# A change to a kernel

A Trainium2 kernel in raw Bass. Each change is traced through the code before it is run; then its result is given, and at the end why.

## The inputs

From the reference program:

~~~python
kernel_name = 'mk_flamingo_gated_d1_seqx_r4_1c551d'
~~~

The reference program's inputs, by name, type and shape:

~~~text
x: float32 [32, 128, 256]
ctx_768: float32 [32, 128, 192]
g_xattn: float32 [1]
g_ffn: float32 [1]
L0_xattn_Wq: float32 [256, 1024]
L0_xattn_Wk: float32 [192, 1024]
L0_xattn_Wv: float32 [192, 1024]
L0_xattn_Wo: float32 [1024, 256]
L0_xattn_bo: float32 [256]
L0_ffn_gate_w: float32 [8, 256]
L0_ffn_fc1_w: float32 [8, 1024, 256]
L0_ffn_fc1_b: float32 [8, 1, 1024]
L0_ffn_fc2_w: float32 [8, 1024, 256]
L0_ffn_fc2_b: float32 [8, 1, 256]
~~~

## The kernel

This version passes the check below. Parts that the changes do not touch are left out, as marked.

~~~python
import concourse.bass as bass
from concourse import mybir
from contextlib import ExitStack
P = 128
B, S, D, DE = 32, 128, 256, 192
HEADS, DH = 16, 64
INNER = HEADS * DH
E, H = 8, 1024
N = B * S
CAP = 2 * ((N + E - 1) // E)
EPS = 1e-5
SCALE = 1.0 / 8.0
GB = 4
NG = B // GB
TOK = GB * S
NP = HEADS // 2
DK = D // P
# ... lines 18 to 20 left out
EH = CAP // P
W = D + 2
# ... lines 23 to 25 left out
LINE_UP = 64 // 4
def pass_gate(eng, sem):
    eng.sem_inc(sem, 1)
class Route:
    def __init__(self, sb, tag, nb, u32):
        self.nb = nb
        self.logits, self.top, self.topi = sb(f"logits{tag}", [P, nb, E]), sb(f"top{tag}", [P, nb, E]), sb(f"topi{tag}", [P, nb, E], u32)
        self.choice, self.gdiff = sb(f"choice{tag}", [P, 2, nb]), sb(f"gdiff{tag}", [P, nb])
        self.mask, self.before = sb(f"mask{tag}", [P, 2, nb + 1, E]), sb(f"before{tag}", [P, 2, nb + 1, E])
        self.place, self.loc = sb(f"place{tag}", [P, 3, nb, E]), sb(f"loc{tag}", [P, 3, nb])
        self.late, self.slot = sb(f"late{tag}", [P, 2, nb]), sb(f"slot{tag}", [P, 2, nb])
        self.slots = sb(f"slots{tag}", [P, 2, nb], u32)
class Steps:
    def __init__(self, eng, sem):
        self.eng, self.sem, self.base, self.n = eng, sem, 0, 0
    def mark(self, ins):
        ins.then_inc(self.sem, 1)
        self.n += 1
        return self.n
    def after(self, n=None):
        self.eng.wait_ge(self.sem, self.base + (self.n if n is None else n))
    def enter(self, base):
        self.base, self.n = base, 0
# ... lines 49 to 55 stand in the diff
    g, j = divmod(u, NP)
    if g == 0:
        return ["GC"] if j == 5 else []
    return MISC.get(j, [])
def gated_block(nc, x, ctxT, g_x, g_f, wq, wk, wv, wo, bo, gateT, fc1T, fc1b, fc2, fc2b, out):
    f32 = mybir.dt.float32
    disp = nc.dram_tensor("disp", [E * CAP, W], f32, kind="Internal").ap()
    weights = nc.dram_tensor("weights", [2, 2, TOK, P], f32, kind="Internal").ap()
    x_v = x.rearrange("b p d -> p b d")
    out_v = out.rearrange("b p d -> p b d")
    out_rows = out.rearrange("b p d -> (b p) d")
    with ExitStack() as keep:
        def sem(name):
            return keep.enter_context(nc.semaphore(name))
        fixed = keep.enter_context(nc.sbuf_tensor("fixed", [P, W + 2], f32))
        blank, tanh_g = fixed[:, 0:W], fixed[:, W:W + 2]
        taken = keep.enter_context(nc.sbuf_tensor("taken", [P, 2, 2, E], f32))
        ident = keep.enter_context(nc.sbuf_tensor("ident", [P, P], f32))
        first = keep.enter_context(nc.sbuf_tensor("first", [P, E, EH], f32))
        keep.enter_context(nc.sbuf_tensor("round_up", [P, ROUND_UP], f32))
        w1_raw = keep.enter_context(nc.sbuf_tensor("w1_raw", [P, DK, H], f32))
        w2_raw = keep.enter_context(nc.sbuf_tensor("w2_raw", [P, HK, D], f32))
        w1_split = [keep.enter_context(nc.sbuf_tensor(f"w1_split{n}", [P, DK, H], mybir.dt.float32r)) for n in range(2)]
        w2_split = [keep.enter_context(nc.sbuf_tensor(f"w2_split{n}", [P, HK, D], mybir.dt.float32r)) for n in range(2)]
        s_e0_lo = sem("e0_lo")
        shared = (s_e0_lo, first, blank, taken, tanh_g, ident, w1_raw, w2_raw, w1_split, w2_split)
        block = keep.enter_context(nc.Block())
        with ExitStack() as ctx:
            attention(nc, ctx, block, sem, x_v, out_v, disp, weights, ctxT, g_x, g_f, wq, wk, wv, wo, bo, gateT, fc1T, fc2, shared)
        with ExitStack() as ctx:
            experts(nc, ctx, block, sem, out_rows, disp, fc1T, fc1b, fc2, fc2b, shared)
# ... lines 87 to 96 left out
def attention(nc, ctx, block, sem, x_v, out_v, disp, weights, ctxT, g_x, g_f, wq, wk, wv, wo, bo, gateT, fc1T, fc2, shared):
# ... lines 98 to 101 left out
    s_e0_lo, first, blank, taken, tanh_g, ident, w1_raw, w2_raw, w1_split, w2_split = shared
    (wq_h, wq_l), (wo_h, wo_l) = w1_split, w2_split
    blocks = [w1_raw[:, par, :].rearrange("p (h t) -> p h t", h=2) for par in range(2)]
# ... lines 105 to 109 left out
    xT_h, xT_l = sb("xT_h", [P, DK, TOK], f32r), sb("xT_l", [P, DK, TOK], f32r)
    c_h, c_l, c_d, c_t = ([sb(f"{n}{par}", [P, TOK], f32r) for par in range(2)] for n in ("c_h", "c_l", "c_d", "c_t"))
    c_raw = sb("c_raw", [P, 2, TOK])
# ... lines 113 to 115 left out
    rows = sb("rows", [P, 3, GB, D])
    xn, xr, x1 = (rows[:, n] for n in range(3))
    flat_rows = rows.rearrange("p a b d -> p a (b d)")
    q_sb, k_sb = sb("q_sb", [P, TOK]), [sb(f"k_sb{par}", [P, TOK]) for par in range(2)]
    pT = sb("pT", [P, 2, TOK])
    sb("line_up", [P, LINE_UP])
    aT_h, aT_l = sb("aT_h", [P, NP, TOK], f32r), sb("aT_l", [P, NP, TOK], f32r)
    packed = sb("packed", [P, GB, W])
    flat_packed = packed.rearrange("p b w -> p (b w)")
    packed_last = [c_raw.rearrange("p a t -> p (a t)")[:, 0:2 * W].rearrange("p (b w) -> p b w", b=2), packed[:, 0:2, :]]
    wv_raw, wk_raw = [work[:, 0:INNER], flat_rows[:, 1]], [flat_rows[:, 2], flat_packed[:, 0:INNER]]
    tri, ones, iota = (sb(n, [P, P]) for n in ("tri", "ones", "iota"))
    bias_o = sb("bias_o", [P, D])
# ... lines 129 to 144 left out
    def ps(name):
        return ctx.enter_context(nc.psum_tensor(name, [P, TOK], f32))
    key_bank, value_bank, query_bank, out_bank = ps("key_bank"), ps("value_bank"), ps("query_bank"), ps("out_bank")
    score = [ps("score0"), ps("score1")]
    probT = [ps("probT0"), ps("probT1")]
    (
        s_consts, s_wo_in, s_c_in, s_x_in, s_xr_in, s_small_in, s_w_hi,
        s_w_lo, s_tanh, s_bias_o, s_blank, s_q_ready, s_k_ready, s_v_ready, s_s_ready, s_pt_ready,
        s_av_ready, s_o_ready, s_xt_ready, s_lg_ready, s_pr_ready, s_packed, s_f_ready, s_at_hi,
        s_f_hi, s_q_done, s_k_done, s_v_done, s_pt_done0, s_pt_done1, s_at_split, s_f_split, s_negmax,
        s_exp, s_p_ready, s_o_done, s_xa_done, s_xb_done, s_lg_done, s_pr_done, s_first_done, s_stats1,
        s_rstd1, s_xn_ready, s_stats2, s_rstd2, s_xn2_ready, s_mask_ready, s_gdiff, s_gexp,
        s_slot_ready, s_blank_out, s_disp, s_disp_done, s_c_ready, s_xr_ready, s_x1_out, s_w_rest,
        s_dve_self, s_pool_self, s_dve_gate, s_pool_gate, s_e0_in, s_c0_hi, s_e0_hi, s_gc_ready, s_gc_done,
        s_shift, s_shift2, s_before, s_lt_ready, s_lt_done, s_second, s_minus_mean, s_pair_in, s_beat, s_probs_out,
    ) = (sem("a_" + name) for name in (
        "consts", "wo_in", "c_in", "x_in", "xr_in", "small_in", "w_hi",
        "w_lo", "tanh", "bias_o", "blank", "q_ready", "k_ready", "v_ready", "s_ready", "pt_ready",
        "av_ready", "o_ready", "xt_ready", "lg_ready", "pr_ready", "packed", "f_ready", "at_hi",
        "f_hi", "q_done", "k_done", "v_done", "pt_done0", "pt_done1", "at_split", "f_split", "negmax",
        "exp", "p_ready", "o_done", "xa_done", "xb_done", "lg_done", "pr_done", "first_done", "stats1",
        "rstd1", "xn_ready", "stats2", "rstd2", "xn2_ready", "mask_ready", "gdiff", "gexp",
        "slot_ready", "blank_out", "disp", "disp_done", "c_ready", "xr_ready", "x1_out", "w_rest",
        "dve_self", "pool_self", "dve_gate", "pool_gate", "e0_in", "c0_hi", "e0_hi", "gc_ready", "gc_done",
# ... lines 169 to 175 stand in the diff
            "O0": (s_o_done, 2 * g - 1), "O1": (s_o_done, 2 * g), "XA": (s_xa_done, g), "XB": (s_xb_done, g),
            "LT": (s_lt_done, g), "LX": (s_lg_done, g), "PR": (s_pr_done, g), "GC": (s_gc_done, 1),
        }[kind]
    def query_bank_free(u):
        kinds = misc_of(u - 1) if u else []
        return misc_done(kinds[0], (u - 1) // NP) if kinds else (s_q_done, u)
    def last_bank(b):
        return (query_bank, value_bank, score[0], score[1])[b]
    def attended_bank(w):
        return key_bank if w == STEPS - 1 else out_bank
    @block.sync
    def _(sp):
        def load_x(g, dst, done_sem):
            sp.dma_start(rows[:, dst], x_v[:, bass.ds(g * GB, GB), :]).then_inc(done_sem, 16)
        def load_ctx(g):
            cols = bass.ds(g * TOK, TOK)
            sp.dma_start(c_raw[:, 0, :], ctxT[0:P, cols]).then_inc(s_c_in, 16)
            sp.dma_start(c_raw[0:R2, 1, :], ctxT[P:DE, cols]).then_inc(s_c_in, 16)
            sp.dma_start(c_raw[R2:P, 1, :], ctxT[P:DE, cols]).then_inc(s_c_in, 16)
        load_x(0, 0, s_x_in)
        load_ctx(0)
        def load_kv(w, dst, half, done_sem):
            cols = slice(half * HALF, (half + 1) * HALF)
# ... lines 199 to 201 left out
        for half in range(2):
            cols = slice(half * HALF, (half + 1) * HALF)
            load_kv(wv, wv_raw[half], half, s_wv_in[half])
            if half == 0:
                sp.dma_start(w1_raw[:, :, 0:P], wq[:, 0:P].rearrange("(k p) n -> p k n", p=P)).then_inc(s_pair_in, 16)
                sp.dma_start(wk_raw[0][:, 0:P], wk[0:P, 0:P]).then_inc(s_pair_in, 16)
                sp.dma_start(wk_raw[0][0:R2, HALF:HALF + P], wk[P:DE, 0:P]).then_inc(s_pair_in, 16)
                sp.dma_start(wk_raw[0][R2:P, HALF:HALF + P], wk[P:DE, 0:P]).then_inc(s_pair_in, 16)
                pair_cols = slice(P, HALF)
                sp.dma_start(w1_raw[:, :, pair_cols], wq[:, pair_cols].rearrange("(k p) n -> p k n", p=P)).then_inc(s_wq_in[0], 16)
                sp.dma_start(wk_raw[0][:, P:HALF], wk[0:P, pair_cols]).then_inc(s_wk_in[0], 16)
                sp.dma_start(wk_raw[0][0:R2, HALF + P:INNER], wk[P:DE, pair_cols]).then_inc(s_wk_in[0], 16)
                sp.dma_start(wk_raw[0][R2:P, HALF + P:INNER], wk[P:DE, pair_cols]).then_inc(s_wk_in[0], 16)
            else:
                sp.dma_start(w1_raw[:, :, cols], wq[:, cols].rearrange("(k p) n -> p k n", p=P)).then_inc(s_wq_in[1], 16)
                load_kv(wk, wk_raw[1], 1, s_wk_in[1])
        for k, (src, n) in enumerate(((g_x, 0), (g_f, 1))):
            sp.dma_start(tanh_g[:, n:n + 1], src.rearrange("(o n) -> o n", o=1).to_broadcast([P, 1])).then_inc(s_small_in, 16)
        sp.dma_start(bias_o[:, :], bo.rearrange("(o n) -> o n", o=1).to_broadcast([P, D])).then_inc(s_small_in, 16)
        sp.dma_start(gate_sb[:, :, :], gateT.rearrange("(k p) e -> p k e", p=P)).then_inc(s_small_in, 16)
        sp.dma_start(w2_raw[:, :, :], wo.rearrange("(j p) n -> p j n", p=P)).then_inc(s_wo_in, 16)
        def bounce(w):
            for hh in range(2):
                sp.wait_ge(s_p_ready, 2 * w + hh + 1)
                if w > 1:
                    sp.wait_ge((s_pt_done0, s_pt_done1)[hh], w - 1)
                sp.dma_start(weights[w % 2, hh].rearrange("(b p) k -> p b k", p=P),
# ... lines 229 to 239 stand in the diff
                sp.wait_ge(s_w_lo, 3)
# ... lines 241 to 269 stand in the diff
        sp.wait_ge(s_c_ready, 1)
        load_ctx(1)
        for u in range(STEPS):
            step(u)
        for done in (s_pt_done0, s_pt_done1):
            sp.wait_ge(done, BOUNCED)
        load_first_layer(sp, fc1T, 0, w1_raw, s_e0_in)
        store(NG - 1, NG + 1)
        sp.wait_ge(s_x1_out, 16 * NG)
        sp.wait_ge(s_disp_done, NG + 1)
        sp.wait_ge(s_x_in, 16 * NG)
        sp.wait_ge(s_c_in, 48 * NG)
    @block.gpsimd
    def _(pool):
        me = Steps(pool, s_pool_self)
        me.mark(nc.gpsimd.memset(ident[:, :], 0.0))
        me.mark(nc.gpsimd.memset(tri[:, :], 1.0))
        nc.gpsimd.memset(ones[:, :], 1.0)
        nc.gpsimd.memset(lower_half[:, :], 0.0)
        nc.gpsimd.memset(mhalf[:, :], -0.5)
        for r in (route, *halves):
            nc.gpsimd.memset(r.mask[:, :, :, :], 0.0)
            nc.gpsimd.memset(r.before[:, :, :, :], 0.0)
# ... lines 293 to 303 left out
        nc.gpsimd.memset(blank[:, 0:D], 0.0)
        nc.gpsimd.memset(blank[:, D:D + 1], float(N))
        nc.gpsimd.memset(blank[:, D + 1:W], 0.0).then_inc(s_blank, 1)
        me.mark(nc.gpsimd.iota(token[:, :], pattern=[[P, GB]], base=-TOK, channel_multiplier=1,
                               allow_small_or_imprecise_dtypes=True))
        me.after()
        pool.sem_inc(s_consts, 1)
        def copy(out_, in_):
            return nc.gpsimd.tensor_scalar(out_, in_, 1.0, 0.0, ALU.mult, ALU.add)
        def rstd(var_mv, var, r, ready, value, out_sem, b=slice(0, GB)):
# ... lines 314 to 333 left out
        def split(pieces):
# ... lines 335 to 343 left out
            pool.sem_inc(s_w_rest, 1)
        cols, whole = slice(HALF, INNER), slice(0, P)
        pool.wait_ge(s_w_lo, 4)
        pool.wait_ge(s_wv_in[1], 48)
        split([(wv_h[:, cols], wv_l[:, cols], wv_raw[1][:, 0:HALF], whole), (wv_d[:, cols], wv_e[:, cols], wv_raw[1][:, HALF:INNER], slice(R2, P))])
# ... lines 349 to 351 left out
        split([(wk_h[:, cols], wk_l[:, cols], wk_raw[1][:, 0:HALF], whole), (wk_d[:, cols], wk_e[:, cols], wk_raw[1][:, HALF:INNER], slice(0, R2))])
        pool.wait_ge(s_wo_in, 16)
        split([(wo_h[:, j, :], wo_l[:, j, :], w2_raw[:, j, :], whole) for j in range(NP)])
        def add_bias(g):
            pool.wait_ge(s_xr_in, 16 * g)
# ... lines 357 to 360 left out
        def next_tokens():
            pass_gate(pool, s_pool_gate)
            me.mark(nc.gpsimd.tensor_scalar(token[:, :], token[:, :], float(TOK), None, ALU.add))
            me.after()
            pass_gate(pool, s_pool_gate)
        def row_ready(n):
            pool.wait_ge(s_xn2_ready, n)
            pool.wait_ge(s_gexp, n)
            pool.wait_ge(s_slot_ready, n)
            pool.wait_ge(s_packed, n)
            pass_gate(pool, s_pool_gate)
        def scatter(slots, rows_, j, b, landed=s_disp):
            pool.indirect_dma_start(
                out=disp[:, :], out_offset=bass.IndirectOffsetOnAxis(ap=slots[:, j, b:b + 1], axis=0),
                in_=rows_[:, b, :], in_offset=None, bounds_check=E * CAP - 1, oob_is_err=False).then_inc(landed, 16)
        def prepare(g):
            pool.wait_ge(s_disp_done, g)
            next_tokens()
            copy(packed[:, :, D], token[:, :]).then_inc(s_packed, 1)
            row_ready(g)
        def scatter_alone(g, j):
            for b in range(GB):
                pool.wait_ge(s_disp, 16 * (2 * GB * (g - 1) + GB * j + b))
                scatter(route.slots, packed, j, b)
        def scatter_last_but_one(g):
            for j in range(2):
                pool.wait_ge(s_disp, 16 * (2 * GB * (g - 1) + GB * j))
                for b in range(GB):
# ... lines 389 to 395 stand in the diff
        def iteration(g, has_prev, has_next):
            if has_prev:
                add_bias(g)
            if g > 1:
                prepare(g - 1)
                scatter_alone(g - 1, 0)
            if g == 0:
                split_ctx(1)
            if has_next:
                rstd(mv1, var1, rstd1, s_stats1, g + 2, s_rstd1)
            if g > 1:
                scatter_alone(g - 1, 1)
                dispatched(g - 1)
            if has_prev:
                rstd(mv2, var2, rstd2, s_stats2, g, s_rstd2)
            if g == 1:
                dispatched(0)
            if g < NG - 2:
                pool.wait_ge(s_k_ready, NP * (g + 1))
                pool.wait_ge(s_v_ready, NP * (g + 1))
                split_ctx(g + 2)
            if g == NG - 1:
                add_bias(NG)
                prepare(g)
                scatter_last_but_one(g)
        def finish():
            next_tokens()
            copy(packed_last[0][:, :, D], token[:, 0:2]).then_inc(s_packed, 1)
            rstd(mv2, var2, rstd2, s_stats2, NG, s_rstd2, slice(0, 2))
            dispatched(NG - 1)
            copy(packed_last[1][:, :, D], token[:, 2:4]).then_inc(s_packed, 1)
            for h in range(2):
# ... lines 428 to 430 left out
                pool.sem_inc(s_beat, 1)
                if h == 0:
                    rstd(mv2, var2, rstd2, s_stats2, NG + 1, s_rstd2, slice(2, 4))
# ... lines 434 to 437 left out
                pool.sem_inc(s_beat, 1)
            pool.wait_ge(s_disp, 16 * (2 * GB * NG - 2))
            pool.sem_inc(s_disp_done, 1)
# ... lines 441 to 445 left out
    def _(pe):
        mm = nc.tensor.matmul
        pe.wait_ge(s_consts, 1)
        def query(u):
            c = slice((u % NP) * P, (u % NP + 1) * P)
            pe.wait_ge(*query_bank_free(u))
            if u % NP == 0:
                pe.wait_ge(s_f_split, 2 * (u // NP) + 2)
# ... lines 454 to 457 left out
            if u == NP // 2:
# ... lines 459 to 464 left out
        def keys_main(i):
            g, j = divmod(i, NP)
            c = slice(j * P, (j + 1) * P)
# ... lines 468 to 473 left out
            if i == NP // 2:
# ... lines 475 to 481 left out
        def keys_rest(i):
            g, j = divmod(i, NP)
            c = slice(j * P, (j + 1) * P)
            mm(key_bank[:, :], wk_e[0:R2, c], c_d[g % 2][0:R2, :], start=False, stop=True).then_inc(s_k_ready, 1)
        def values_main(bank, i):
            g, n = divmod(i, NP)
            b, half = n % GB, n // GB
            cols, keys = slice(half * HALF, (half + 1) * HALF), slice(b * P, (b + 1) * P)
# ... lines 490 to 497 left out
        def values_rest(bank, i):
            g, n = divmod(i, NP)
            b, half = n % GB, n // GB
            cols, keys = slice(half * HALF, (half + 1) * HALF), slice(b * P, (b + 1) * P)
# ... lines 502 to 506 left out
        def transpose_probs(w):
            for hh in range(2):
                pe.wait_ge(s_p_ready, 2 * w + hh + 1)
                pe.wait_ge((s_pt_done0, s_pt_done1)[hh], w)
# ... lines 511 to 513 left out
        def weigh_values(w):
            g, j = divmod(w, NP)
            bank = attended_bank(w)
            pe.wait_ge(s_v_done, NP * g + GB * (j // GB + 1))
            pe.wait_ge(s_pt_done0, w + 1)
            pe.wait_ge(s_pt_done1, w + 1)
            for b in range(GB):
                for hh in range(2):
                    cols = slice((j % 4) * P + hh * DH, (j % 4) * P + (hh + 1) * DH)
                    last = mm(bank[hh * DH:(hh + 1) * DH, b * P:(b + 1) * P], v_sb[:, j // 4, b, cols],
                              pT[:, hh, b * P:(b + 1) * P], start=True, stop=True)
            last.then_inc(s_av_ready, 1)
        def scores(u):
# ... lines 527 to 529 left out
            for b in range(GB):
                for hh in range(2):
                    r, t = slice(hh * DH, (hh + 1) * DH), slice(b * P, (b + 1) * P)
# ... lines 533 to 535 left out
        def project_out(bank, g, b0):
# ... lines 537 to 540 left out
            for i in range(2):
                o, t = bank[:, i * D:(i + 1) * D], slice((b0 + i) * P, (b0 + i + 1) * P)
                for j in range(NP):
                    if i == 0 and j == NP - 1:
# ... lines 545 to 547 left out
                    last = mm(o, aT_l[:, j, t], wo_h[:, j, :], start=False, stop=(j == NP - 1))
# ... lines 549 to 555 left out
        def misc(kind, bank, g):
            if kind in ("O0", "O1"):
                project_out(bank, g, 0 if kind == "O0" else 2)
            elif kind in ("XA", "XB"):
                pe.wait_ge(s_o_done, 2 * g)
# ... lines 561 to 588 left out
        def project_pairs(pairs, batches):
            for j in pairs:
                pe.wait_ge(s_at_split, STEPS - NP + j + 1)
                for b in batches:
                    o, t = last_bank(b)[:, 0:D], slice(b * P, (b + 1) * P)
                    mm(o, aT_h[:, j, t], wo_h[:, j, :], start=(j == 0), stop=False)
                    mm(o, aT_h[:, j, t], wo_l[:, j, :], start=False, stop=False)
                    last = mm(o, aT_l[:, j, t], wo_h[:, j, :], start=False, stop=(j == NP - 1))
                    if j == NP - 1 and b % 2 == 1:
                        last.then_inc(s_o_ready, 1)
        def step(u):
# ... lines 600 to 613 left out
            if kinds:
                pe.wait_ge(s_q_done, u + 1)
                misc(kinds[0], query_bank, u // NP)
            if kinds[1:]:
                pe.wait_ge(s_at_split, w)
                misc(kinds[1], out_bank, u // NP)
            if u % NP == NP - 1 and u + 1 < STEPS:
                pe.wait_ge(s_xn_ready, u // NP + 2)
# ... lines 622 to 631 left out
            if w >= 0:
                if kinds[1:]:
                    pe.wait_ge(*misc_done(kinds[1], u // NP))
# ... lines 635 to 637 left out
        def wait_warm(bank, count):
            keep_warm(nc, bank, wk_h[:, 0:P], wk_h[:, 0:TOK], count)
        def finish():
            def transpose_x1(half):
                pe.wait_ge(s_o_done, 2 * NG - 1 + half)
                pe.wait_ge((s_pt_done0, s_pt_done1)[half], 8 * NG)
# ... lines 644 to 699 left out
    def _(act):
# ... lines 701 to 712 left out
        high(wk_h[:, 0:P], wk_raw[0][:, 0:P])
        high(wk_d[:, 0:P], wk_raw[0][:, HALF:HALF + P]).then_inc(s_w_hi, 1)
        for k in range(DK):
            act.wait_ge(s_f_ready, k + 1)
            high(xT_h[:, k, :], (query_bank, out_bank)[k][:, :]).then_inc(s_f_hi, 1)
        act.wait_ge(s_wq_in[0], 16)
        high(wq_h[:, :, P:HALF], w1_raw[:, :, P:HALF]).then_inc(s_w_hi, 1)
        act.wait_ge(s_wk_in[0], 48)
        high(wk_h[:, P:HALF], wk_raw[0][:, P:HALF])
        high(wk_d[:, P:HALF], wk_raw[0][:, HALF + P:INNER]).then_inc(s_w_hi, 1)
        act.wait_ge(s_v_ready, 1)
        high(v_sb[:, 0, 0, :], value_bank[:, :]).then_inc(s_v_done, 1)
        def normalise_x1(batches, dst, ready, n):
            act.wait_ge(ready, n)
            for i, b in enumerate(batches):
                last = nc.scalar.activation(dst[:, i, 0:D], x1[:, b, :], ACT.Identity, bias=shift2[:, b:b + 1], scale=rstd2[:, b:b + 1])
            return last
        def gates():
            act.wait_ge(s_small_in, 64)
            nc.scalar.activation(tanh_g[:, :], tanh_g[:, :], ACT.Tanh).then_inc(s_tanh, 1)
        def attention_high(w):
            act.wait_ge(s_av_ready, w + 1)
            high(aT_h[:, w % NP, :], attended_bank(w)[:, :]).then_inc(s_at_hi, 1)
# ... lines 736 to 742 stand in the diff
                c = hh * GB + b
                last = nc.scalar.activation(probs[w % 2][:, c, :], score[hh][:, b * P:(b + 1) * P], ACT.Exp,
                                            bias=negmax[:, w % 2, c:c + 1], accum_out=sums[:, w % 2, c:c + 1])
            last.then_inc(s_exp, 1)
        def keys_out(i):
            act.wait_ge(s_k_ready, i + 1)
            high(k_sb[i % 2][:, :], key_bank[:, :]).then_inc(s_k_done, 1)
        def values_out(i):
            g, n = divmod(i, NP)
            act.wait_ge(s_v_ready, i + 1)
            if g > 0 and n % GB == 0:
                act.wait_ge(s_av_ready, NP * (g - 1) + GB * (n // GB + 1))
            high(v_sb[:, n // GB, n % GB, :], value_bank[:, :]).then_inc(s_v_done, 1)
        def step(u):
            g, kinds = u // NP, misc_of(u)
            if u > 0:
                exponentials(u - 1, 0)
            if u > 3:
                attention_high(u - 4)
            if u > 0:
                exponentials(u - 1, 1)
            act.wait_ge(s_q_ready, u + 1)
            high(q_sb[:, :], query_bank[:, :], SCALE).then_inc(s_q_done, 1)
            if "XA" in kinds:
                act.wait_ge(s_xt_ready, 2 * g - 1)
                high(xn2T[:, 0, :], query_bank[:, :]).then_inc(s_xa_done, 1)
            if "LT" in kinds:
                act.wait_ge(s_lt_ready, g)
                high(logitsT[:, :], query_bank[:, 0:P]).then_inc(s_lt_done, 1)
            if "PR" in kinds:
                act.wait_ge(s_gdiff, g)
                act.wait_ge(s_disp_done, g)
                nc.scalar.activation(packed[:, :, D + 1], route.gdiff[:, :], ACT.Exp).then_inc(s_gexp, 1)
            if g > 1 and u % NP == 0:
                normalise_x1((2, 3), packed[:, 2:4], s_shift2, g - 1).then_inc(s_xn2_ready, 1)
            if u % NP == NP - 1 and g < NG - 1:
                for k in range(DK):
                    act.wait_ge(s_f_ready, 2 * g + 3 + k)
                    high(xT_h[:, k, :], probT[k][:, :]).then_inc(s_f_hi, 1)
            if u == 0:
                keys_out(0)
            if u + 1 < STEPS:
                keys_out(u + 1)
            if u + V_AHEAD < STEPS:
                values_out(u + V_AHEAD)
            if "PR" in kinds:
# ... lines 789 to 794 stand in the diff
            attention_high(STEPS - 3)
            exponentials(STEPS - 1, 1)
            normalise_x1((2, 3), packed[:, 2:4], s_shift2, NG - 1).then_inc(s_xn2_ready, 1)
            attention_high(STEPS - 2)
            attention_high(STEPS - 1)
            act.wait_ge(s_e0_in, 32)
            for k in range(DK):
                high(wq_h[:, k, :], w1_raw[:, k, :]).then_inc(s_e0_hi, 1)
            for half in range(2):
                act.wait_ge(s_xt_ready, 2 * (NG - 1) + 1 + half)
                high(xn2T[:, :, half * 2 * P:(half + 1) * 2 * P],
                     probT[half][:, :].rearrange("p (k t) -> p k t", k=DK)).then_inc(s_xa_done, 1)
                if half == 1:
                    act.wait_ge(s_o_ready, 2 * NG)
                    high(wo_h[:, :, :], w2_raw[:, :, :]).then_inc(s_e0_hi, 1)
                normalise_x1((2 * half, 2 * half + 1), packed_last[half], s_shift2, NG + half).then_inc(s_xn2_ready, 1)
                act.wait_ge(s_gdiff, NG + half)
                nc.scalar.activation(packed_last[half][:, :, D + 1], halves[half].gdiff[:, :], ACT.Exp).then_inc(s_gexp, 1)
        for u in range(STEPS):
            step(u)
        finish()
    @block.vector
    def _(dve):
        me = Steps(dve, s_dve_self)
        V = nc.vector
# ... lines 820 to 867 left out
        def route_masks(r, n):
# ... lines 869 to 879 left out
            V.tensor_tensor(r.mask[:, :, 0:r.nb, :], iota[:, 0:E].unsqueeze(1).unsqueeze(1).to_broadcast([P, 2, r.nb, E]),
                            r.choice[:, :, :].unsqueeze(3).to_broadcast([P, 2, r.nb, E]), ALU.is_equal).then_inc(s_mask_ready, 1)
            V.tensor_scalar(r.slot[:, 0, :], r.choice[:, 0, :], float(CAP), None, ALU.mult)
            V.tensor_scalar(r.slot[:, 1, :], r.choice[:, 1, :], float(CAP), float(CAP - 1), ALU.mult, ALU.add)
        def route_before(r, n):
# ... lines 885 to 893 left out
            dve.sem_inc(s_before, 1)
# ... lines 895 to 899 left out
        def route_counts(r, n, bank):
            dve.wait_ge(s_pr_ready, n)
            pr = bank[:, 0:2 * (r.nb + 1) * E].rearrange("p (j b e) -> p j b e", j=2, b=r.nb + 1)
            V.tensor_tensor(r.place[:, 0:2], pr[:, :, 0:r.nb, :], taken[:, (n + 1) % 2].unsqueeze(2).to_broadcast([P, 2, r.nb, E]),
                            ALU.add)
            V.tensor_tensor(taken[:, n % 2], pr[:, :, r.nb, :], taken[:, (n + 1) % 2], ALU.add).then_inc(s_pr_done, 1)
        def route_slots(r, n, landed):
            dve.wait_ge(s_pr_done, n)
            i = me.mark(V.tensor_tensor(r.place[:, 0:2], r.place[:, 0:2], r.mask[:, :, 0:r.nb, :], ALU.mult))
            i = me.mark(V.tensor_tensor(r.place[:, 2], r.mask[:, 1, 0:r.nb, :],
                                        taken[:, n % 2, 0, :].unsqueeze(1).to_broadcast([P, r.nb, E]), ALU.mult))
            me.after(i)
            i = me.mark(V.tensor_reduce(r.loc[:, :, :], r.place[:, :, :, :], axis=AX, op=ALU.add))
            me.after(i)
            i = me.mark(V.tensor_tensor(r.loc[:, 2, :], r.loc[:, 2, :], r.loc[:, 1, :], ALU.add))
            i = me.mark(V.tensor_tensor(r.slot[:, 0, :], r.slot[:, 0, :], r.loc[:, 0, :], ALU.add))
            i = me.mark(V.tensor_tensor(r.slot[:, 1, :], r.slot[:, 1, :], r.loc[:, 1, :], ALU.subtract))
            me.after(i)
            i = me.mark(V.tensor_scalar(r.late[:, :, :], r.loc[:, 0:3:2, :], float(CAP), BIG, ALU.is_ge, ALU.mult))
            me.after(i)
            if landed:
                dve.wait_ge(s_disp_done, landed)
            V.tensor_tensor(r.slots[:, :, :], r.slot[:, :, :], r.late[:, :, :], ALU.add).then_inc(s_slot_ready, 1)
        def attention_low(w):
            dve.wait_ge(s_at_hi, w + 1)
            low(aT_l[:, w % NP, :], attended_bank(w)[:, :], aT_h[:, w % NP, :]).then_inc(s_at_split, 1)
        def maxima(w):
            for hh in range(2):
                dve.wait_ge(s_s_ready, 2 * w + 1 + hh)
                V.tensor_reduce(negmax[:, w % 2, hh * GB:(hh + 1) * GB],
                                score[hh][:, :].rearrange("p (i k) -> p i k", i=GB), axis=AX, op=ALU.max,
                                negate=True).then_inc(s_negmax, 1)
        def probs_out(w):
# ... lines 933 to 944 stand in the diff
            n = me.mark(V.reciprocal(rsum[:, c], sums[:, w % 2, c]))
            me.after(n)
            V.tensor_tensor(probs[w % 2][:, c, :], probs[w % 2][:, c, :],
                            rsum[:, c].unsqueeze(2).to_broadcast([P, GB, P]), ALU.mult).then_inc(s_p_ready, 1)
        def residual_start(g):
            dve.wait_ge(s_xr_ready, g)
            if g > 1:
                dve.wait_ge(s_x1_out, 16 * g - 16)
                dve.wait_ge(s_xn2_ready, g - 1)
        def residual(g, bank, n):
            dve.wait_ge(s_o_ready, 2 * g - 1 + n)
            V.scalar_tensor_tensor(out=x1[:, 2 * n:2 * n + 2, :], in0=bank[:, :].rearrange("p (b d) -> p b d", b=2),
                                   scalar=tanh_g[:, 0:1], in1=xr[:, 2 * n:2 * n + 2, :], op0=ALU.mult,
                                   op1=ALU.add).then_inc(s_o_done, 1)
        def step(u):
            g, j = divmod(u, NP)
# ... lines 961 to 966 stand in the diff
                route_before(route, g)
                gate_logits(route, g, slice(0, GB))
            if u > 0:
                scale_probs(u - 1, 0)
# ... lines 971 to 983 stand in the diff
                dve.wait_ge(s_o_done, 2 * g)
                whole_stats(row_stats(x1, stats2, (2, 3)), stats2, mv2, s_stats2)
            if g > 1 and j == 0:
                route_slots(route, g - 1, g - 1)
            if u > 0:
                scale_probs(u - 1, 1)
            if u == 4:
                dve.wait_ge(s_tanh, 1)
                V.tensor_scalar(bias_o[:, :], bias_o[:, :], tanh_g[:, 0:1], None, ALU.mult).then_inc(s_bias_o, 1)
            if has_next and j == NP - 1:
                for k in range(DK):
                    dve.wait_ge(s_f_hi, 2 * g + 3 + k)
                    low(xT_l[:, k, :], probT[k][:, :], xT_h[:, k, :]).then_inc(s_f_split, 1)
            if has_prev and j == 3:
                residual_start(g)
                residual(g, query_bank, 0)
                dve.wait_ge(s_o_done, 2 * g - 1)
                row_stats(x1, stats2, (0, 1))
                residual(g, out_bank, 1)
            if has_prev and j == 4:
                dve.wait_ge(s_xt_ready, 2 * g)
                V.tensor_copy(xn2T[:, 1, :], out_bank[:, :]).then_inc(s_xb_done, 1)
            if has_prev and j == 6:
                route_logits(route, g, query_bank[:, 0:P].rearrange("p (b c) -> p b c", b=GB)[:, :, 0:E])
            if g == 0 and j == 5:
                dve.wait_ge(s_gc_ready, 1)
                for k in range(DK):
                    last = V.scalar_tensor_tensor(out=gate_sb[:, k, :], in0=query_bank[:, 0:E], scalar=-1.0 / D, in1=gate_sb[:, k, :],
# ... lines 1012 to 1015 left out
        def finish():
# ... lines 1017 to 1028 left out
            def residual_half(half):
                dve.wait_ge(s_o_ready, 2 * NG - 1 + half)
                for b in (2 * half, 2 * half + 1):
                    last = V.scalar_tensor_tensor(out=x1[:, b, :], in0=last_bank(b)[:, 0:D], scalar=tanh_g[:, 0:1], in1=xr[:, b, :],
                                                  op0=ALU.mult, op1=ALU.add)
                last.then_inc(s_o_done, 1)
            def stats_half(half):
                both = (2 * half, 2 * half + 1)
                dve.wait_ge(s_o_done, 2 * NG - 1 + half)
                whole_stats(row_stats(x1, stats2, both), stats2, mv2, s_stats2, both)
            def choose_half(half):
                both = slice(2 * half, 2 * half + 2)
# ... lines 1041 to 1061 left out
            V.tensor_tensor(first[:, :, :], rank[:, :, :],
                            taken[:, (NG + 1) % 2, 0, :].unsqueeze(2).to_broadcast([P, E, EH]), ALU.is_lt).then_inc(s_first_done, 1)
# ... lines 1064 to 1072 left out
def experts(nc, ctx, block, sem, out_rows, disp, fc1T, fc1b, fc2, fc2b, shared):
# ... lines 1074 to 1077 left out
    s_e0_lo, first, blank, taken, tanh_g, ident, w1_raw, w2_raw, w1_split, w2_split = shared
    w1_h, w1_l = [w1_split[0], sb("w1_h1", [P, DK, H], f32r)], [w1_split[1], sb("w1_l1", [P, DK, H], f32r)]
    w2_h, w2_l = [w2_split[0], sb("w2_h1", [P, HK, D], f32r)], [w2_split[1], sb("w2_l1", [P, HK, D], f32r)]
    eo = [sb(f"eo_{n}", [P, GB, D]) for n in range(2)]
    rT_h, rT_l = sb("rT_h", [P, DK, TOK], f32r), sb("rT_l", [P, DK, TOK], f32r)
    hid = [sb(f"hid{n}", [P, TOK]) for n in range(2)]
    sb("line_up_hid", [P, LINE_UP])
    hid_h, hid_l = sb("hid_h", [P, HK, TOK], f32r), sb("hid_l", [P, HK, TOK], f32r)
    shares_b2 = sb("shares_b2", [P, GB, D])
    first_rows = sb("first_rows", [P, GB, W])
    blocks = [sb(f"blocks_{n}", [P, DK, TOK]) for n in range(2)]
    turned = sb("turned", [P, DK, TOK])
    tags = [sb(f"tags_{n}", [P, GB, W - D]) for n in range(2)]
    b2 = [sb(f"b2_{n}", [P, D]) for n in range(2)]
# ... lines 1092 to 1095 left out
    def ps(name):
        return ctx.enter_context(nc.psum_tensor(name, [P, TOK], f32))
# ... lines 1098 to 1104 left out
    ) = (sem("e_" + name) for name in (
# ... lines 1106 to 1112 left out
    disp_v = disp.rearrange("(e s) w -> e s w", e=E)
# ... lines 1114 to 1122 left out
    def _(sp):
        def load_bias(e, par):
            sp.dma_start(b1[par][:, :], fc1b[bass.ds(e, 1), :, :].rearrange("o p m -> p (o m)")).then_inc(biases[par], 16)
            sp.dma_start(b2[par][:, :], fc2b[bass.ds(e, 1), 0, :].to_broadcast([P, D])).then_inc(biases[par], 16)
        def step(e, nxt, par, first=False):
# ... lines 1128 to 1137 left out
            load_bias(nxt, 1 - par)
# ... lines 1139 to 1144 left out
        def load_rows(e, half):
            src = disp_v[bass.ds(e, 1), half * TOK:(half + 1) * TOK, :]
            for k in range(DK):
                for q in range(P // SQ):
                    d = slice(k * P + q * SQ, k * P + (q + 1) * SQ)
                    sp.dma_start(blocks[half][q * SQ:(q + 1) * SQ, k, :].rearrange("s (t d) -> s t d", d=SQ),
                                 src[:, :, d].rearrange("o (t s) d -> s (o t) d", s=SQ)).then_inc(rows_in[half], 16)
            sp.dma_start(tags[half][:, :, :], src[:, :, D:W].rearrange("o (i p) w -> p (o i) w", p=P)).then_inc(rows_in[half], 16)
        sp.dma_start(first_rows[:, :, :], disp[0:TOK, :].rearrange("(i p) w -> p i w", p=P)).then_inc(s_first_rows, 16)
# ... lines 1154 to 1169 left out
    def _(pool):
        def scatter(n, e, par, half):
# ... lines 1172 to 1183 left out
        def step(e, par):
            for half in range(2):
                scatter(2 * e + half, e, par, half)
# ... lines 1187 to 1194 left out
    def _(pe):
# ... lines 1196 to 1202 left out
        def first_up():
            c = [slice(m * P, (m + 1) * P) for m in range(2)]
# ... lines 1205 to 1215 left out
        def group(n, e, par, half):
            if n == 0:
                first_up()
            for m in range(2 if n == 0 else 0, HK):
# ... lines 1220 to 1229 left out
                c = slice(m * P, (m + 1) * P)
                o = up_bank(n, m)[:, :]
                for k in range(DK):
                    mm(o, w1_h[par][:, k, c], rT_h[:, k, :], start=(k == 0), stop=False)
                    mm(o, w1_h[par][:, k, c], rT_l[:, k, :], start=False, stop=False)
                    last = mm(o, w1_l[par][:, k, c], rT_h[:, k, :], start=False, stop=(k == DK - 1))
                last.then_inc(s_up_ready, 1)
            for k, i in [(k, i) for tiles in (((0, 1), (2,), (3,)) if n < LAST else ((0,), (1,), (2,), (3,))) for k in range(HK) for i in tiles]:
# ... lines 1238 to 1241 left out
                t = slice(i * P, (i + 1) * P)
                o = down[i][:, 0:D]
                if k == 0 and i == 0:
                    mm(down[0][:, 0:P // 2], hid_h[:, 0, t], w2_h[par][:, 0, 0:P // 2], start=True, stop=True)
                mm(o, hid_h[:, k, t], w2_h[par][:, k, :], start=(k == 0), stop=False)
                mm(o, hid_h[:, k, t], w2_l[par][:, k, :], start=False, stop=False)
                last = mm(o, hid_l[:, k, t], w2_h[par][:, k, :], start=False, stop=(k == HK - 1))
                if k == HK - 1:
                    last.then_inc(s_down_ready, 1)
        def wait_warm(count):
            keep_warm(nc, down[0], w1_h[0][:, 0, 0:P], w1_h[0][:, 0, 0:TOK], count)
# ... lines 1253 to 1260 left out
    def _(act):
        def split_high(e, par):
            act.wait_ge(s_w_in, 16 * e)
            nc.scalar.activation(w1_h[par][:, :, :], w1_raw[:, :, :], ACT.Copy).then_inc(s_w_hi, 1)
            act.wait_ge(s_w2_in, 16 * e)
            nc.scalar.activation(w2_h[par][:, :, :], w2_raw[:, :, :], ACT.Copy).then_inc(s_w_hi, 1)
# ... lines 1267 to 1275 left out
        def group(n, e, par, half):
            if half == 0:
                act.wait_ge(biases[par], 16 * (e - par) + 32)
            for m in range(HK):
# ... lines 1280 to 1282 left out
                nc.scalar.activation(hid[m % 2][:, :], up_bank(n, m)[:, :], ACT.Relu, bias=b1[par][:, m:m + 1]).then_inc(s_hid, 1)
            if n < LAST:
                high_rows(n + 1)
            if half == 0 and e < E - 1:
                split_high(e + 1, 1 - par)
# ... lines 1288 to 1290 left out
            for i in range(GB):
                last = nc.scalar.activation(shares_b2[:, i, :], b2[par][:, :], ACT.Copy, scale=gate[half][:, i:i + 1])
# ... lines 1293 to 1300 left out
    def _(dve):
        me = Steps(dve, s_dve_self)
        V = nc.vector
        def meta(n, e, half):
# ... lines 1305 to 1308 left out
            tag = first_rows[:, :, D:W] if n == 0 else tags[half][:, :, :]
# ... lines 1310 to 1320 left out
        def turn_rows(n):
            dve.wait_ge(rows_in[n % 2], loads_of(n))
            for k in range(DK):
                V.transpose(turned[:, k, :], blocks[n % 2][:, k, :]).then_inc(s_turned, 1)
# ... lines 1325 to 1329 left out
        def split_first_layer(e, par):
            dve.wait_ge(s_w_hi, 2 * e - 1)
            V.tensor_tensor(w1_l[par][:, :, :], w1_raw[:, :, :], w1_h[par][:, :, :].bitcast(f32), ALU.subtract).then_inc(s_w1_lo, 1)
        def split_second_layer(e, par):
            dve.wait_ge(s_w_hi, 2 * e)
            V.tensor_tensor(w2_l[par][:, :, :], w2_raw[:, :, :], w2_h[par][:, :, :].bitcast(f32),
                            ALU.subtract).then_inc(s_w_lo, 1)
        def group(n, e, par, half):
            if half == 0:
                dve.wait_ge(biases[par], 16 * (e - par) + 32)
# ... lines 1340 to 1349 left out
            if e < E - 1:
                (split_first_layer, split_second_layer)[half](e + 1, 1 - par)
            dve.wait_ge(s_shares_b2, n + 1)
            for i in range(GB):
                dve.wait_ge(s_down_ready, 4 * n + i + 1)
                V.scalar_tensor_tensor(out=eo[half][:, i, :], in0=down[i][:, 0:D], scalar=gate[half][:, i:i + 1],
# ... lines 1356 to 1362 left out
def kernel(**inputs):
# ... lines 1364 to 1384 left out
    out = nc.dram_tensor("out_dram", (B, S, D), _mybir.dt.float32, kind="ExternalOutput").ap()
# ... lines 1386 to 1388 left out
~~~

## The check

Each version is built for the chip and then run in the instruction-level simulator with its race detector on. The run must end, and the outputs must be finite and agree with the reference within bounds. A version can fail by a data race, a semaphore race, a deadlock, NaN or inf, wrong values, a read of memory that it has not written, or a refusal by the build. The simulator fills memory that was never written with NaN and refuses most reads of bytes that still belong to an earlier tile. The race detector takes semaphore waits and drains, with what follows from them, as order. Queue order serves between TensorE's matmuls and transposes, except in the row-tile case below; on another engine it does not order a compute instruction's write after an earlier compute instruction's read, whatever the distance. It also counts as data races, when nothing orders them, two engines on one PSUM bank and 32-partition quadrant, reads included; two matmuls from different row tiles of one tiling mode into one bank and quadrant; and two Pool instructions in which different Q7 cores both read or both write the same 16 partitions, the cores being counted from each operand's start partition. A wait on an engine's compute instruction covers its earlier compute instructions. Most reads of SBUF or PSUM bytes last written under another tensor's name are refused, padding included.

## Change 1, to the kernel above

~~~diff
--- before.py
+++ after.py
@@ -49,7 +49,6 @@
 STEPS = NG * NP
 MISC = {3: ["O0", "O1"], 4: ["XA", "XB"], 5: ["LT"], 6: ["LX"], 7: ["PR"]}
 BOUNCED = STEPS - 3
-BLANKS = 8
 QUAD = 32
 SQ = 32
 def misc_of(u):
@@ -169,7 +168,7 @@
         "shift", "shift2", "before", "lt_ready", "lt_done", "second", "minus_mean", "pair_in", "beat", "probs_out",
     ))
     s_store = [sem(f"a_store{hh}") for hh in range(2)]
-    s_blocks = [[sem(f"a_blocks{hh}{par}") for par in range(2)] for hh in range(2)]
+    s_blocks = [sem(f"a_blocks{par}") for par in range(2)]
     s_wv_in, s_wq_in, s_wk_in = ([sem(f"a_{n}_in{half}") for half in range(2)] for n in ("wv", "wq", "wk"))
     def misc_done(kind, g):
         return {
@@ -229,11 +228,11 @@
                              probs[w % 2][:, hh * GB:(hh + 1) * GB, :]).then_inc(s_store[hh], 16)
             for hh in range(2):
                 sp.wait_ge(s_store[hh], 16 * (w + 1))
-                sp.sem_inc(s_probs_out, 1)
-                for q in range(P // SQ):
-                    sp.dma_start(blocks[w % 2][q * SQ:(q + 1) * SQ, hh, :].rearrange("s (t d) -> s t d", d=SQ),
-                                 weights[w % 2, hh][:, q * SQ:(q + 1) * SQ].rearrange("(t s) d -> s t d", s=SQ)).then_inc(
-                                     s_blocks[hh][w % 2], 16)
+            sp.sem_inc(s_probs_out, 1)
+            for q in range(P // SQ):
+                sp.dma_start(blocks[w % 2][q * SQ:(q + 1) * SQ, :, :].rearrange("s h (t d) -> s (h t) d", d=SQ),
+                             weights[w % 2].rearrange("h r k -> (h r) k")[:, q * SQ:(q + 1) * SQ].rearrange(
+                                 "(t s) d -> s t d", s=SQ)).then_inc(s_blocks[w % 2], 16)
         def step(u):
             g, j = divmod(u, NP)
             if u == 1:
@@ -241,29 +240,21 @@
                 sp.wait_ge(s_w_rest, 2)
             if 0 < u <= BOUNCED:
                 bounce(u - 1)
-            if g > 0 and j == 0:
-                if g > 1:
-                    sp.wait_ge(s_o_done, 2 * g - 2)
-                load_x(g - 1, 1, s_xr_in)
             if g < NG - 1 and j == 0:
                 sp.wait_ge(s_f_ready, 2 * g + 2)
                 load_x(g + 1, 0, s_x_in)
-            if g < NG - 2 and j == (4, 1)[min(g, 1)]:
+            if j == 4:
+                if g > 0:
+                    sp.wait_ge(s_o_done, 2 * g)
+                load_x(g, 1, s_xr_in)
+            if g < NG - 2 and j == (5, 3)[min(g, 1)]:
                 sp.wait_ge(s_c_ready, g + 2)
                 load_ctx(g + 2)
-            if 1 <= u <= BLANKS:
-                sp.wait_ge(s_blank, 1)
-                rows_of = slice((u - 1) * E * CAP // BLANKS, u * E * CAP // BLANKS)
-                sp.dma_start(disp[rows_of, :].rearrange("(t p) w -> p t w", p=P),
-                             blank[:, :].unsqueeze(1).to_broadcast([P, E * CAP // BLANKS // P, W])).then_inc(s_blank_out, 16)
-            if u == BLANKS + 2:
+            if u == NP + 3:
                 sp.wait_ge(s_w_rest, 4)
                 load_second_layer(sp, fc2, 0, w2_raw, s_e0_in)
             if g > 0 and j == 5:
                 store(g - 1, g)
-            if g == NG - 1 and j == 5:
-                sp.wait_ge(s_o_done, 2 * NG - 2)
-                load_x(NG - 1, 1, s_xr_in)
         def store(g, whole):
             sp.wait_ge(s_stats2, whole)
             sp.dma_start(out_v[:, bass.ds(g * GB, GB), :], x1).then_inc(s_x1_out, 16)
@@ -389,7 +380,7 @@
                     scatter(route.slots, packed, j, b)
         def dispatched(g):
             if isinstance(g, int) and g == 0:
-                pool.wait_ge(s_blank_out, 16 * BLANKS)
+                pool.wait_ge(s_blank_out, 16 * E)
             else:
                 pool.wait_ge(s_disp, 16 * 2 * GB * g)
             pool.sem_inc(s_disp_done, 1)
@@ -736,7 +727,7 @@
         def exponentials(w, hh):
             act.wait_ge(s_negmax, 2 * w + 1 + hh)
             if 1 < w < BOUNCED + 2:
-                act.wait_ge(s_probs_out, 2 * (w - 2) + hh + 1)
+                act.wait_ge(s_probs_out, w - 1)
             elif w > 1:
                 act.wait_ge(s_pt_ready, 2 * (w - 2 - BOUNCED) + hh + 1)
             for b in range(GB):
@@ -789,6 +780,10 @@
                 normalise_x1((0, 1), packed[:, 0:2], s_shift2, g)
             if u == 1:
                 gates()
+            if 1 <= u <= E:
+                act.wait_ge(s_blank, 1)
+                act.dma_start(disp[(u - 1) * CAP:u * CAP, :].rearrange("(t p) w -> p t w", p=P),
+                              blank[:, :].unsqueeze(1).to_broadcast([P, CAP // P, W])).then_inc(s_blank_out, 16)
         def finish():
             attention_high(STEPS - 4)
             exponentials(STEPS - 1, 0)
@@ -933,12 +928,11 @@
             for hh, pt_done in enumerate((s_pt_done0, s_pt_done1)):
                 dve.wait_ge(s_pt_ready, 2 * (w - BOUNCED) + 1 + hh)
                 V.tensor_copy(pT[:, hh, :], probT[hh][:, :]).then_inc(pt_done, 1)
-        def turn_probs(w):
-            if w > 0:
+        def turn_probs(w, hh):
+            if w > 0 and hh == 0:
                 dve.wait_ge(s_av_ready, w)
-            for hh, pt_done in enumerate((s_pt_done0, s_pt_done1)):
-                dve.wait_ge(s_blocks[hh][w % 2], 16 * (P // SQ) * (w // 2 + 1))
-                V.transpose(pT[:, hh, :], blocks[w % 2][:, hh, :]).then_inc(pt_done, 1)
+            dve.wait_ge(s_blocks[w % 2], 16 * (P // SQ) * (w // 2 + 1))
+            V.transpose(pT[:, hh, :], blocks[w % 2][:, hh, :]).then_inc((s_pt_done0, s_pt_done1)[hh], 1)
         def scale_probs(w, hh):
             c = slice(hh * GB, (hh + 1) * GB)
             dve.wait_ge(s_exp, 2 * w + 1 + hh)
@@ -961,6 +955,8 @@
             has_prev, has_next = g > 0, g < NG - 1
             if u > 0:
                 maxima(u - 1)
+            if u > 2:
+                turn_probs(u - 3, 0)
             if has_prev and j == 7:
                 route_masks(route, g)
             if has_prev and j == 7:
@@ -971,13 +967,13 @@
             if u > 3:
                 attention_low(u - 4)
             if u > 2:
-                turn_probs(u - 3)
-            if has_next and j == (2, 3, 1)[min(g, 2)]:
+                turn_probs(u - 3, 1)
+            if has_next and j == (2, 3, 2)[min(g, 2)]:
                 dve.wait_ge(s_x_in, 16 * g + 32)
                 row_stats(xn, stats1, (0, 1))
-            if has_next and j == (3, 4, 2)[min(g, 2)]:
+            if has_next and j == (3, 4, 3)[min(g, 2)]:
                 whole_stats(row_stats(xn, stats1, (2, 3)), stats1, mv1, s_stats1)
-            if has_next and j == (5, 5, 4)[min(g, 2)]:
+            if has_next and j == 5:
                 dve.wait_ge(s_rstd1, g + 2)
                 normalise(xn, xn, mv1, rstd1, s_xn_ready)
             if has_prev and j == 4:
~~~

### Trace

1. The hunks, in order.
- `BLANKS` is removed.
- `s_blocks` becomes one semaphore per parity.
- `bounce`: one `s_probs_out` increment per w; four reloads of both heads from `weights[w % 2]` into `blocks[w % 2]`.
- Sync `step`: the `xr` load (`rows[:, 1]`, `s_xr_in`) moves to j == 4 of its own group; `load_ctx` moves to j = 5 or 3; the blanking of `disp` leaves; `load_second_layer` moves to u = 11.
- `dispatched(0)` expects `16 * E`.
- `exponentials` expects `s_probs_out >= w - 1`.
- ScalarE issues the blanking DMAs at u = 1..8.
- `turn_probs` splits by hh; half 0 moves directly behind `maxima`.
- Statistics and normalisation of `xn` move one step later for g >= 2.

Constants: NG = 8, NP = 8, STEPS = 64, BOUNCED = 61, CAP = 1024, P // SQ = 4.

2. Counts. `s_blocks[w % 2]` gains 64 per bounce; the wait `64 * (w // 2 + 1)` is 64 for w = 0 and 1, 128 for w = 2, 1984 for w = 60. Can bounce w+2 fill the count of bounce w? It first requires `pt_done >= w + 1` on both heads, so both transposes of w have passed their waits. That also orders the overwrite of `weights[w % 2]` and `blocks[w % 2]`. `s_probs_out` reaches w + 1 after both stores of w; `exponentials(w)` needs the stores of w - 2, value w - 1: 1 at w = 2, 61 at w = 62, the total of bounces 0..60. The counts agree.

3. Reload shape. The destination is [32, 32, 32]: (h t) with h step 512 and t step 32 over 16, mergeable. The source `(h r) k` is contiguous, 1024 rows, row = t*32 + s, so the merged t equals h*16 + t. The bytes land as before, 1024 descriptors per DMA, well below the 65,535 limit in the Trainium skill page "DMA: Bandwidth & Descriptors".

4. Blanking from ScalarE. Rows `(u - 1) * 1024` to `u * 1024` equal the old slices, eight DMAs, 128 = `16 * E`. The same page names ACT as a hardware-descriptor queue, and no cast occurs. `act.wait_ge(s_blank, 1)` orders the read of `blank`; `dispatched(0)` precedes `prepare(1)` and every scatter. Closed by those two waits.

5. Does the early `turn_probs(u - 3, 0)` close a cycle? It needs bounce(u-3), whose `s_p_ready >= 2(u-3)+2` came from vector step u-2 and whose `pt_done >= u-4` came from step u-2 as well. It also needs `s_av_ready >= u - 3`, that is `weigh_values(u-4)`, which `attention_low(u - 4)` needed later in the same step already. The placement of `weigh_values` in the TensorE step is left out (lines 600 to 613, 635 to 637). ScalarE runs `attention_high(u - 4)` before the query evacuation of step u, and TensorE's `misc` of step u follows that evacuation, so `weigh_values(u-4)` precedes `misc` of step u. At j = 7, `PR` therefore depends on `route_masks` without blocking the transpose ahead of it. The hh = 1 transpose is covered by the `s_av_ready` wait already passed at hh = 0. No cycle in the printed lines.

6. The `xr` load for g > 0. Counts: load g brings `s_xr_in` to 16(g+1); `add_bias(g+1)` waits `16 * (g+1)`; total 128 for `add_bias(8)`. The wait `s_o_done >= 2 * g` covers `residual(g, out_bank, 1)`, the last reader of the previous `xr`, at vector step 8g+3, which followed `s_xr_ready >= g` and thus the Pool write. Sync step 8g+4 issues bounce(8g+3) first, and vector step 8g+3 needs bounces only up to 8g. For g = 7 the value is 14, as in the removed block. Ordered, with no circular wait.

7. The `xr` load for g = 0. It moves from u = 8 to u = 4 with no wait of its own. Who else uses `rows[:, 1]`? `wv_raw = [work[...], flat_rows[:, 1]]`, so `wv_raw[1]` is these bytes: written by `load_kv` (`s_wv_in[1]`), read by the Pool's first `split`, which ends in `pool.sem_inc(s_w_rest, 1)`. The step opens with `if u == 1: sp.wait_ge(s_w_lo, 3)`, and the diff context shows `sp.wait_ge(s_w_rest, 2)` at line 241, indented inside an `if`. Line 239 is `if u == 1:` by the hunk numbering only if 240 is the `s_w_lo` line: `def step` at 237, `divmod` 238, `if` 239, `s_w_lo` 240, `s_w_rest` 241. So both waits fall at u = 1. Value 2 includes the first increment, the wv split; bounce(0) also needs it, since it overwrites `w1_raw`. The load at u = 4 follows that wait on the sync sequencer. This is the line that orders it.

8. `load_ctx(g + 2)` keeps `s_c_ready >= g + 2`. For g = 0 the Pool gives value 2 at `split_ctx(1)`, after the start-up splits. For g = 1 value 3 comes from `split_ctx(2)` at the end of iteration 0, after `rstd` and `s_k_ready`, `s_v_ready >= 8`. Later is the easier side for the wait. The consumer `split_ctx(g + 2)` waits for keys 8(g+1), produced near step 8g+7, beyond j = 5. Nothing blocks.

9. `load_second_layer` at u = 11 against `BLANKS + 2` = 10 before; its wait `s_w_rest >= 4` (the wo split reading `w2_raw`) is unchanged. One step later only.

10. Later statistics, g = 2 to 6. `s_stats1` value g+2 now comes at j = 3, after `attention_low` and before `residual_start(g)`. The Pool order is `add_bias(g)`, `prepare(g-1)`, scatter, `rstd` on stats1, scatter, `dispatched`, `rstd` on stats2. Of these, `residual_start(g)` needs only `add_bias(g)`, which comes first; `prepare(g-1)` needs `route_slots` and `s_xn2_ready` from j = 0. Does anything at j <= 3 on VectorE need the Pool beyond `rstd1`? `route_slots(route, g-1, g-1)` needs `s_disp_done >= g - 1`: `dispatched(0)` gives 1 and `dispatched(g-2)` gives g-1, in iteration g-1. Satisfied earlier. `normalise` at j = 5 waits `s_rstd1`; TensorE needs `s_xn_ready` at j = 7. `XA` at j = 4 may depend on `s_rstd2` through left-out lines; stats2 comes at vector j = 4 and `rstd1` needs only j = 3. `PR` at j = 7 needs `s_disp_done >= g`, from `dispatched(g-1)` after `rstd1`. For g = 1 the indices 3, 4, 5 are unchanged.

11. New vector neighbours. At j = 3 `whole_stats(..., stats1, ...)` precedes `row_stats(x1, stats2, ...)`; at j = 5 `normalise` writes `xn` after the stats reads, ordered through `s_stats1` and `s_rstd1`. Group 0 and 1 orders hold. Shared scratch inside these helpers is left out. The hh = 0 transpose touches only SBUF (`blocks`, `pT`), so no PSUM bank pairing arises; `pT[:, 0]` is overwritten after `s_av_ready >= w`.

12. Removed waits. `s_o_done >= 2g - 2` at j = 0 guarded only `xr`; `s_blank` moved with its DMA; `s_o_done >= 14` at j = 5 is replaced in step 6. `store(g - 1, g)` keeps `s_stats2`. The vector `finish` at line 1017 onward is left out; steps 3..63 call both halves for w = 0..60, all 61 bounces, so `pt_done` reaches BOUNCED.

13. Weighing. No fault follows from the printed lines. The riskiest new access is the load into `rows[:, 1]` at u = 4 over `wv_raw[1]`, closed by `sp.wait_ge(s_w_rest, 2)` at u = 1. The residual risk is a cycle through the unprinted TensorE step at the earlier transpose. The forecast is that the version passes.

Verdict before the run: it passes the check (chance of passing: 80 in 100).

### Result

The version passed the check. It also gave the right result on a Trainium2 chip.

## Why change 1 passed

A near version produced NaN or inf:

~~~text
NonfiniteError: disp has 320 nan elements, 1.953125%
~~~

From that version to this one (the hunks that bear on the fault; 4 others are left out):

~~~diff
--- before.py
+++ after.py
@@ -251,10 +251,4 @@
                 sp.wait_ge(s_c_ready, g + 2)
                 load_ctx(g + 2)
-            if u == 0:
-                sp.wait_ge(s_blank, 1)
-                sp.dma_start(disp[0:TOK, :].rearrange("(t p) w -> p t w", p=P),
-                             blank[:, :].unsqueeze(1).to_broadcast([P, TOK // P, W])).then_inc(s_blank_out, 16)
-                sp.dma_start(disp[TOK:E * CAP, D:W].rearrange("(t p) w -> p t w", p=P),
-                             blank[:, D:W].unsqueeze(1).to_broadcast([P, (E * CAP - TOK) // P, W - D])).then_inc(s_blank_out, 16)
             if u == NP + 3:
                 sp.wait_ge(s_w_rest, 4)
@@ -387,5 +381,5 @@
         def dispatched(g):
             if isinstance(g, int) and g == 0:
-                pool.wait_ge(s_blank_out, 32)
+                pool.wait_ge(s_blank_out, 16 * E)
             else:
                 pool.wait_ge(s_disp, 16 * 2 * GB * g)
@@ -787,4 +781,8 @@
             if u == 1:
                 gates()
+            if 1 <= u <= E:
+                act.wait_ge(s_blank, 1)
+                act.dma_start(disp[(u - 1) * CAP:u * CAP, :].rearrange("(t p) w -> p t w", p=P),
+                              blank[:, :].unsqueeze(1).to_broadcast([P, CAP // P, W])).then_inc(s_blank_out, 16)
         def finish():
             attention_high(STEPS - 4)
~~~

The place where the near version broke is the blanking of `disp`, which in this version moved to ScalarE. The expert phase's `load_rows` reads the data columns of all `TOK` rows of a half, whether or not a token was scattered there. So every row must be written at full width first. This rule comes from the code and from the simulator's NaN fill.

The passing version does that. `act.dma_start(disp[(u - 1) * CAP:u * CAP, :]...)` runs for u = 1 to 8, covering all 8192 rows and all `W` columns. `pool.wait_ge(s_blank_out, 16 * E)` then holds the scatters back until all eight DMAs have landed.

The near version blanked only `disp[0:TOK, :]` in full and `disp[TOK:E * CAP, D:W]` beyond it. Columns `0:D` of empty slots past row 511 were never written. Its message fits: 320 at 1.953125% means 16384 elements, which is 512 rows by `SQ` = 32 columns, the size of one `load_rows` data DMA. 320 is then ten empty rows of 32. The message does not name the instruction, so `load_rows` is the likely reader. The effect of such rows on a chip is not run.

The trace in hindsight. Step 4 closed the place that the near version exposes, by showing that the new slices equal the old ones and sum to 128. It never named the reader `load_rows`, and step 13 ranked the `rows[:, 1]` load as riskier.

Step 5 rested on the left-out TensorE step, step 7 on the left-out body of `split` and the left-out lines between the splits, step 8 on the unprinted `s_c_ready` increments, and steps 10 and 11 on unprinted helpers. The pass settles the doubt about a cycle at the early transpose, since this version's simulator run and its chip run both ended. The race detector also accepted the early `xr` load.

To carry over. When the DMAs that pre-fill a scatter target are moved or narrowed, compare the rows and columns they write with everything the later loads read, empty slots included. Recount the wait that holds the scatters behind the fill.
